# A change to a kernel

A Trainium2 kernel in raw Bass. Each change is traced through the code before it is run; then its result is given, and at the end why.

## The inputs

From the reference program:

~~~python
kernel_name = 'mk_prb_d1_jaxref_r4_a5c8c1'
~~~

The reference program's inputs, by name, type and shape:

~~~text
L0_attn_x: float32 [8, 1024, 256]
L0_attn_Wq: float32 [256, 1024]
L0_attn_bq: float32 [1024]
L0_attn_Wkv: float32 [256, 256]
L0_attn_bkv: float32 [256]
L0_attn_Wo: float32 [1024, 256]
L0_ffn_W_r: float32 [256, 256]
L0_ffn_W_k: float32 [256, 256]
L0_ffn_W_v: float32 [256, 256]
L0_ffn_mu_r: float32 [256]
L0_ffn_mu_k: float32 [256]
~~~

## The kernel

This version passes the check below. Parts that the changes do not touch are left out, as marked.

~~~python
import concourse.bass as bass
from concourse import mybir
from contextlib import ExitStack
B, T, E = 8, 1024, 256
H, D = 8, 128
P = 128
CT = E // P
CHUNK = 256
TPC = CHUNK // P
NC = T // CHUNK
NT = T // P
PAIRS = H // 2
SUB = P // H
STEPS = NT * H
SCALE = float(D) ** -0.5
EPS = 1e-5
MASKED = 1e30
HUGE = 3e38
T_LAG = 6
PV_LAG = 8
V_LAG = 3
F_LAG = (4, 4, 4, 4, 4, 4, 4, 4)
H_LAG = (7, 7, 7, 7, 7, 7, 7, 7)
L_LAG = ((7, 8), (7, 8), (7, 8), (7, 8), (7, 8), (7, 8), (7, 8), (7, 8))
MODE = ("0000", "0000", "1111", "1111", "1111", "1111", "1111", "1111")
SCALED = ()
EARLY = (0, 0, 0, 0, 0, 0, 0, 0)
C_LAG = 2
QTMP = 3
ADDED = 4
ADD_ROW = 4
LEAD = 11
PER = TPC * H
LAST_IT = STEPS + LEAD
SHARED = NT // 2 * H
TURNS = (
# ... lines 37 to 77 left out
WO_AT = (17, 25, 33, 41, 49, 57, 66, 73)
AT = {"stats": (-9, -8, -9, -8),
# ... lines 80 to 88 left out
HALVES = (1, 7, 6, 9, 8, 5, 1, 7, 6, 9, 8, 5, 1, 7, 6, 9, 8, 5, 1, 7, 8, 9, 1, 5, 8, 7, 1, 9, 4, 6, 5, 8, 0, 2, 4, 6, 0, 8, 4, 2, 0, 6, 4, 8, 0, 2, 4, 6, 0, 8, 4, 2, 0, 6, 4, 8, 0, 2, 4, 6, 0, 8, 4, 2)
def fillers():
    at = {it: [] for it in range(LAST_IT)}
    for r in range(NT):
        at[WO_AT[r]].append(("WO", r // TPC, r % TPC))
    for c in range(NC):
        for i, kind, ahead, p in TURNS[c]:
            at[c * PER + i].append((kind, c + ahead, p))
    return at
FILL = fillers()
START = [("XT", 0, 0), ("KV", 0, 0), ("Q", 0, 0), ("KT", 0, 0)] + [("Q", 0, p) for p in range(1, PAIRS)]
def halves_of(s):
    return HALVES[s], 1 if s < SHARED else 2
def turns_of(s):
    return int(MODE[s // H][s % H // 2])
def turned(s):
    return s % 2 < turns_of(s)
def packed(s):
    return s >= H and s % H < 2
def sign(s):
    return -1.0 if turned(s) else 1.0
def summed_by_dma(s):
    return turned(s) and not packed(s) and s // H >= ADD_ROW
def zeroed(s):
    return (s + 1) % 2 * SUB
def turned_before(s):
    j, n = halves_of(s)
    found = []
    for half in range(j, j + n):
        back = 1
        while not halves_of((s - back) % STEPS)[0] <= half < sum(halves_of((s - back) % STEPS)):
            back += 1
        if turned((s - back) % STEPS):
            found.append((TURNED.index((s - back) % STEPS), s < back))
    return found
def scaled_by_act(s):
    return s in SCALED and not packed(s)
def width(s):
    return s // H * P + (s % H + 1) * SUB
G_BANK = dict(zip(START, (0, 1, 2, 3, 4, 0, 2)))
for k, u in enumerate([u for it in range(SHARED) for u in FILL[it]]):
    G_BANK[u] = (k + 1) % 3
def turns():
    for it in range(LEAD):
        yield 0, it
    for b in range(B - 1):
        for it in range(LEAD, STEPS):
            yield b, it
        for it in range(LEAD):
            yield b, STEPS + it
            yield b + 1, it
    for it in range(LEAD, LAST_IT):
        yield B - 1, it
def prepared(kind, b, it):
    return [bb * NC + c + 1 for bb in (b, b + 1) for c in range(NC)
            if c * PER + AT[kind][c] + (bb - b) * STEPS == it and bb < B and not absent(bb, c + 1)]
def early(kind):
    return [1] if AT[kind][0] < 0 else []
def absent(b, c):
    return c == NC and b == B - 1
def t_banks(s):
    n = s // H + 1
    return [] if turned(s) else [(k, min(4, n - k)) for k in range(0, n, 4)]
def users_before():
    order = [(None, u) for u in START]
    for b, it in turns():
        if it >= T_LAG and it - T_LAG < STEPS:
            order += [(b, ("T", it - T_LAG, m)) for m in range(len(t_banks(it - T_LAG)))]
        order += [(b, u) for u in FILL[it] if not absent(b, u[1])]
        if SHARED <= it < STEPS:
            order.append((b, ("S", it, 0)))
    last, before = {}, {}
    for b, u in order:
        if u[0] == "S":
            bank = u[1] % 2 + 1
        elif u[0] == "T":
            bank = 3 + (T_FIRST[u[1]] + u[2]) % 2
        else:
            bank = G_BANK.get(u, 0)
        before[b, u] = last.get(bank)
        last[bank] = b, u
    return before
T_FIRST = [sum(len(t_banks(r)) for r in range(s)) for s in range(STEPS + 1)]
T_BODY = T_FIRST[STEPS]
N_FIRST = [sum((r + 1) % 2 + (not scaled_by_act(r)) + packed(r) for r in range(s)) for s in range(STEPS + 1)]
N_BODY = N_FIRST[STEPS]
TURNED = [s for s in range(STEPS) if turned(s)]
SUMMED = [s for s in TURNED if summed_by_dma(s)]
OTHERS = [s for s in TURNED if not summed_by_dma(s)]
FETCHED = [s for s in range(0, STEPS, 2) if turned(s)]
WITHIN = [s for s in FETCHED if packed(s)]
C_FIRST = [sum(1 for r in range(s) if scaled_by_act(r)) for s in range(STEPS + 1)]
BEFORE = users_before()
def build(nc, x_d, wq_d, wkv_d, wo_d, wr_d, wk_d, wv_d, bq_d, bkv_d, mu_d, pet_d, out_d, park_d):
    F, R = mybir.dt.float32, mybir.dt.float32r
    ALU, ACT = mybir.AluOpType, mybir.ActivationFunctionType
    x_v = x_d.rearrange("b (c t p) e -> (b c) p t e", t=TPC, p=P)
    out_v = out_d.rearrange("b (n p) e -> (b n) p e", p=P)
    with ExitStack() as ctx:
        def sb(name, shape, dt=F):
            return ctx.enter_context(nc.sbuf_tensor(name, shape, dt))
        def pb(name, shape):
            return ctx.enter_context(nc.psum_tensor(name, shape, F))
        def sem(name):
            return ctx.enter_context(nc.semaphore(name))
# ... lines 194 to 197 left out
        pt = [sb(f"pt{i}", [P, 2 + i, 2 * NT * P], R) for i in range(2)]
# ... lines 199 to 208 left out
        vn = sb("vn", [P, NT, D], R)
# ... lines 210 to 230 left out
        X = sb("X", [P, 10, T // 2])
# ... lines 232 to 234 left out
        Y = sb("Y", [P, 2, 4, NT, 32])
# ... lines 236 to 238 left out
        pO = pb("pO", [P, 512])
# ... lines 240 to 246 left out
        NAMES = ("wkv", "wq0", "wq1", "wk", "wr", "wv", "wo0", "wo1")
# ... lines 248 to 268 left out
        added = [sem(f"added{i}") for i in range(ADDED)]
        v_ready = sem("v_ready")
        vs_zero = sem("vs_zero")
        x_zero = sem("x_zero")
        vs_loaded = sem("vs_loaded")
        within_lo = sem("within_lo")
        q_sum = sem("q_sum")
# ... lines 276 to 298 left out
        parked = [sem(f"parked{i}") for i in range(2)]
        landed = [sem(f"landed{i}") for i in range(4)]
        scaled = sem("scaled")
        turned_hi = sem("turned_hi")
        turned_lo = sem("turned_lo")
        t_filled = sem("t_filled")
        t_hi = sem("t_hi")
        t_lo = sem("t_lo")
        pv_done = sem("pv_done")
        o_hi = sem("o_hi")
        o_lo = sem("o_lo")
        dve_passed = sem("dve_passed")
        pool_passed = sem("pool_passed")
        STAGE = {"wq0": X[:, 0:CT, :],
# ... lines 313 to 319 left out
        W = {"wq0": [w[:, :, 0:H * D // 2] for w in wq], "wq1": [w[:, :, H * D // 2:H * D] for w in wq],
             "wkv": wkv, "wk": wk, "wr": wr, "wv": wv,
             "wo0": [w[:, 0:H // 2, :] for w in wo], "wo1": [w[:, H // 2:H, :] for w in wo]}
        LATE = {2: ("wr", slice(0, CT)), 6: ("wv", slice(0, CT)),
                8: ("wo0", slice(0, 2)), 9: ("wo0", slice(2, 4)), 10: ("wo1", slice(0, 2)), 11: ("wo1", slice(2, 4))}
        def x_row(s, lo, hi):
            j, n = halves_of(s)
            return X[:, j:j + n, :].rearrange("p h n -> p (h n)")[:, lo:hi]
        def within_no(b, s):
            return b * len(WITHIN) + WITHIN.index(s)
        def turned_no(b, s):
            return b * len(TURNED) + TURNED.index(s)
        def fetched_no(b, s):
            return b * len(FETCHED) + FETCHED.index(s - s % 2)
        def added_no(b, s):
            return b * len(SUMMED) + SUMMED.index(s)
        def lo_no(b, s):
            return b * len(OTHERS) + OTHERS.index(s)
        def pair_no(b, s):
            return b * (STEPS // 2) + s // 2
        def pt_of(i, b, s):
            nk = s // H + 1
            return pt[i][:, pair_no(b, s) % (2 + i), 0:2 * nk * P].rearrange("p (t a k c) -> p t a k c", t=2, a=4, c=32)
        def chunk_no(b, c):
            return 0 if b is None else b * NC + c
        def g_bank(*u):
            k = G_BANK.get(u, 0)
            return pT[k - 3][:, :] if k > 2 else pS[k - 1][:, 1, :] if k else pG[:, :]
        block = ctx.enter_context(nc.Block())
        @block.sync
        def _(sp):
            sp.dma_start(xtok[:, 0, :, :], x_v[0, :, :, :]).then_inc(x_loaded[0], 16)
            def load(name, src):
                sp.dma_start(STAGE[name], src.rearrange("(t p) n -> p t n", p=P)).then_inc(w_loaded[name], 16)
            load("wq0", wq_d[:, 0:H * D // 2])
            load("wq1", wq_d[:, H * D // 2:H * D])
            load("wk", wk_d)
            sp.wait_ge(w_loaded["wq1"], 16)
            sp.dma_start(xtok[:, 1, :, :], x_v[1, :, :, :]).then_inc(x_loaded[1], 16)
            load("wr", wr_d)
            sp.dma_start(pet[:, CHUNK:T], pet_d[:, CHUNK:T]).then_inc(pet_loaded[1], 16)
            load("wv", wv_d)
            wo_v = wo_d.rearrange("(t p) n -> p t n", p=P)
            for i, name in enumerate(("wo0", "wo1")):
                sp.dma_start(STAGE[name], wo_v[:, i * H // 2:(i + 1) * H // 2, :]).then_inc(w_loaded[name], 16)
            for c in range(2, NC):
                sp.dma_start(xtok[:, c, :, :], x_v[c, :, :, :]).then_inc(x_loaded[c], 16)
            def store(b, c, t):
                sp.wait_ge(out_ready, b * NT + c * TPC + t + 1)
                sp.dma_start(out_v[b * NT + c * TPC + t, :, :], xtok[:, c, t, :]).then_inc(stored[c], 16)
            def reload(b, c):
                sp.wait_ge(stored[c], (b + 1) * (16 * TPC))
                sp.dma_start(xtok[:, c, :, :], x_v[b * NC + NC + c, :, :, :]).then_inc(x_loaded[c], 16)
            def park(b, s):
                k, m, nk = turned_no(b, s), fetched_no(b, s), s // H + 1
                t = s % 2
                sp.wait_ge(turned_ready, k + 1)
                if m >= 4:
                    sp.wait_ge(landed[m % 4], 64 * (m // 4))
                sp.dma_start(park_d[m % 4, t, :, :, 0:nk * 32],
                             Y[:, k % 2, :, 0:nk, :].rearrange("p a k c -> p a (k c)")).then_inc(parked[k % 2], 16)
            def fetch(b, s):
                g, m, nk = pair_no(b, s), fetched_no(b, s), s // H + 1
                tiles = turns_of(s)
                for t in range(tiles):
                    k = turned_no(b, s + t)
                    sp.wait_ge(parked[k % 2], 16 * (k // 2 + 1))
                if g >= 3:
                    sp.wait_ge(pv_done, g - 2)
                for q in range(4):
                    rows = pt[1][32 * q:32 * (q + 1), g % 3, 0:tiles * nk * P].bitcast(F)
                    sp.dma_start(rows.rearrange("r (x n) -> r x n", n=nk * 32),
                                 park_d[m % 4, 0:tiles, :, q, 0:nk * 32].rearrange("t (a r) n -> r (t a) n", a=4)
                                 ).then_inc(landed[m % 4], 16)
            def stack(b, c):
                n = b * NC + c
                sp.wait_ge(v_ready, n + 1)
                if n:
                    sp.wait_ge(pv_done, (n * TPC - 1) * PAIRS + 1)
                tiles = slice(c * TPC, (c + 1) * TPC)
                sp.wait_ge(v_neg, n + 1)
                for q, part in enumerate((v[0], vn, v[1])):
                    sp.dma_start(vs[32 * q:32 * (q + 1), :, :].bitcast(F), part[0:32, tiles, :].bitcast(F)
                                 ).then_inc(vs_loaded, 16)
            for b, it in turns():
                if it < STEPS and it % PER == (2 if it >= PER else 11):
                    stack(b, it // PER)
                for s in FETCHED:
                    if s + F_LAG[s // H] == it:
                        fetch(b, s)
                if it - V_LAG in TURNED:
                    park(b, it - V_LAG)
                for r in [r for r in range(NT) if min(WO_AT[r] + 1, LAST_IT - 1) == it]:
# ... lines 413 to 416 left out
            for c in range(NC):
                sp.wait_ge(stored[c], 16 * TPC * B)
        @block.gpsimd
        def _(pool):
            nc.gpsimd.memset(ident[:, :], 0.0).then_inc(consts, 1)
            nc.gpsimd.memset(half[:, :], -0.5).then_inc(consts, 1)
            nc.gpsimd.memset(mask[:, :], 0.0).then_inc(consts, 1)
            pool.wait_ge(consts, 3)
            nc.gpsimd.affine_select(out=ident[:, :], in_=ident[:, :], compare_op=ALU.not_equal, fill=1.0,
                                    base=0, pattern=[[-1, P]], channel_multiplier=1).then_inc(consts, 1)
# ... lines 427 to 439 left out
            def inv_std(n):
                pool.wait_ge(var_ready, n + 1)
                nc.gpsimd.tensor_tensor(rstd[:, :], vare[:, :], half[:, :], ALU.pow).then_inc(rstd_ready, 1)
            def split_xt(n):
                pool.wait_ge(xnt_ready, n + 1)
                nc.gpsimd.tensor_tensor(xt[1][:, :, :], xnt[:, :, 1:CHUNK + 1],
                                        xt[0][:, :, :].bitcast(F), ALU.subtract).then_inc(xt_ready, 1)
            def split_v(n, c):
                pool.wait_ge(v_hi, n + 1)
                tiles = slice(c * TPC, (c + 1) * TPC)
                nc.gpsimd.tensor_tensor(v[1][:, tiles, :], kv[:, 0, :].rearrange("p (t n) -> p t n", t=TPC), v[0][:, tiles, :].bitcast(F),
                                        ALU.subtract).then_inc(v_ready, 1)
            def split_q(n, slot, p, i, count=1):
                pool.wait_ge(q_hi, n * PAIRS + p + 1)
                h = 2 * p + i
                nc.gpsimd.tensor_tensor(qt[1][:, slot, :, h, :],
                                        qtmp[:, p % QTMP, i, :].rearrange("p (t q) -> p t q", q=SUB),
                                        qt[0][:, slot, :, h, :].bitcast(F), ALU.subtract).then_inc(q_ready, count)
            def split_both(n, slot, p):
                pool.wait_ge(q_hi, n * PAIRS + p + 1)
                nc.gpsimd.tensor_tensor(qt[1][:, slot, :, 2 * p:2 * p + 2, :].rearrange("p t i q -> p i t q"),
                                        qtmp[:, p % QTMP, :, :].rearrange("p i (t q) -> p i t q", q=SUB),
                                        qt[0][:, slot, :, 2 * p:2 * p + 2, :].bitcast(F).rearrange("p t i q -> p i t q"),
                                        ALU.subtract).then_inc(q_ready, 2)
            def split_mix(n, which):
                pool.wait_ge(mix_hi, 2 * n + which + 1)
                nc.gpsimd.tensor_tensor(mh[1][:, :, :], mix[:, :, :], mh[0][:, :, :].bitcast(F),
                                        ALU.subtract).then_inc(mix_split, 1)
            def turn(b, it):
                for s in [s for s in TURNED if s - s % 2 + L_LAG[s // H][s % 2] == it]:
                    whole = s // H + 1 - packed(s)
                    pool.wait_ge(turned_hi, fetched_no(b, s) + 1)
                    low, high = [pt_of(i, b, s)[:, s % 2, :, 0:whole, :].rearrange("p a k c -> p a (k c)") for i in (1, 0)]
                    if summed_by_dma(s):
                        k = added_no(b, s)
                        pool.dma_start(low.bitcast(F), high.bitcast(F), accum_op=ALU.add).then_inc(added[k % ADDED], 16)
                    else:
                        nc.gpsimd.tensor_tensor(low, low.bitcast(F), high.bitcast(F), ALU.add).then_inc(turned_lo, 1)
                for kind, c, p in FILL[it - 1] if it else []:
                    if absent(b, c):
                        continue
                    if kind == "Q":
                        split_both(chunk_no(b, c), c % 2, p)
                    elif kind == "KT" and c < NC:
                        split_v(chunk_no(b, c), c)
                s = it - 2
                if 0 <= s < STEPS:
                    w = width(s)
                    j = halves_of(s)[0]
                    pool.wait_ge(rec_ready, b * STEPS + s + 1)
                    pool.sem_inc(pool_passed, 1)
                    if packed(s):
                        own = (s % H + 1) * SUB
                        last = x_row(s, s // H * P, (s // H + 1) * P).rearrange("p (i n) -> p i n", i=4)
                        if own < 2 * SUB:
                            nc.gpsimd.memset(last[:, :, own:2 * SUB], 0.0).then_inc(normed, 1)
                        nc.gpsimd.tensor_scalar(last[:, 1:4, 0:own], last[:, 0:1, 0:own].broadcast_to((P, 3, own)),
                                                rec[:, j:j + 1], sign(s), ALU.mult, ALU.mult).then_inc(normed, 1)
                        pool.wait_ge(normed, b * N_BODY + N_FIRST[s + 1] - 1)
                    elif zeroed(s):
                        nc.gpsimd.memset(x_row(s, w, w + zeroed(s)), 0.0).then_inc(normed, 1)
                    if not scaled_by_act(s):
                        nc.gpsimd.tensor_scalar(x_row(s, 0, w), x_row(s, 0, w), rec[:, j:j + 1], sign(s),
                                                ALU.mult, ALU.mult).then_inc(normed, 1)
                for kind, c, p in FILL[it]:
                    if absent(b, c):
                        continue
                    if kind == "XT":
                        split_xt(chunk_no(b, c))
                c, i = it // PER, it % PER
                if it < STEPS:
                    for m in prepared("inv", b, it):
                        inv_std(m)
                    if i == AT["mixr_out"][c]:
                        split_mix(chunk_no(b, c), 1)
                    if i == AT["ka_out"][c]:
                        pool.wait_ge(ka_hi, b * NC + c + 1)
                        nc.gpsimd.tensor_tensor(kh[1][:, :, :], ka[:, :, :], kh[0][:, :, :].bitcast(F),
                                                ALU.subtract).then_inc(ka_split, 1)
                    if i == AT["mixk_out"][c] and not absent(b, c + 1):
                        split_mix(chunk_no(b, c + 1), 0)
                elif it == STEPS + 8 and not absent(b, NC):
                    split_v(chunk_no(b, NC), 0)
# ... lines 523 to 538 left out
        def _(act):
# ... lines 540 to 544 left out
            def weight_hi(name, tiles):
                act.wait_ge(w_loaded[name], 16)
                nc.scalar.copy(W[name][0][:, tiles, :], STAGE[name][:, tiles, :]).then_inc(w_hi[name], 1)
# ... lines 548 to 565 left out
            def kt_out(b, c):
                act.wait_ge(kv_ready, 2 * chunk_no(b, c) + 1)
                k0 = (c % NC) * CHUNK
                nc.scalar.activation(kt[0][:, k0:k0 + CHUNK], kv[:, 0, :], ACT.Copy, scale=-1.0
                                     ).then_inc(kt_hi, 1)
            def v_out(b, c):
                act.wait_ge(v_turned, chunk_no(b, c) + 1)
                if chunk_no(b, c) >= NC:
                    act.wait_ge(vs_loaded, 48 * (chunk_no(b, c) - NC + 1))
                tiles = slice((c % NC) * TPC, (c % NC + 1) * TPC)
                nc.scalar.copy(v[0][:, tiles, :], kv[:, 0, :].rearrange("p (t n) -> p t n", t=TPC)).then_inc(v_hi, 1)
                nc.scalar.activation(vn[:, tiles, :], kv[:, 0, :].rearrange("p (t n) -> p t n", t=TPC), ACT.Copy,
                                     scale=-1.0).then_inc(v_neg, 1)
            def q_out(b, c, p):
                act.wait_ge(q_sum, (chunk_no(b, c) * PAIRS + p) * 2 + 2)
                nc.scalar.copy(qt[0][:, c % 2, :, 2 * p:2 * p + 2, :].rearrange("p t i q -> p i t q"),
                               qtmp[:, p % QTMP, :, :].rearrange("p i (t q) -> p i t q", q=SUB)).then_inc(q_hi, 1)
            def mix_before(n, which):
                if which or n:
                    act.wait_ge(mix_split, 2 * n + which)
                for t in range(CT):
                    m = (1 - which) * CT + t
                    nc.scalar.activation(mix[:, t, :], xnt[:, t, 0:CHUNK], ACT.Copy,
                                         scale=omu[:, m:m + 1]).then_inc(prev_ready, 1)
            def mix_out(n, which):
                if which:
                    act.wait_ge(filled["FK"], n + 1)
                elif n:
                    act.wait_ge(filled["FR"], n)
                act.wait_ge(mix_ready, (2 * n + which + 1) * CT)
                nc.scalar.copy(mh[0][:, :, :], mix[:, :, :]).then_inc(mix_hi, 1)
            def turn(b, it):
                for s in [s for s in FETCHED if s + H_LAG[s // H] == it]:
                    m = fetched_no(b, s)
                    if b or s // 2 > 1:
                        act.wait_ge(pv_done, pair_no(b, s) - 1)
                    act.wait_ge(landed[m % 4], 64 * (m // 4 + 1))
                    high, raw = [pt_of(i, b, s)[:, 0:turns_of(s), :, :, :].rearrange("p t a k c -> p (t a k c)")
                                 for i in (0, 1)]
                    nc.scalar.activation(high, raw.bitcast(F), ACT.Copy, scale=-1.0).then_inc(turned_hi, 1)
                s = it - T_LAG
                if 0 <= s < STEPS:
# ... lines 608 to 668 left out
                if 0 <= first < STEPS and first % 2 == 0:
                    pair = first // 2
                    act.wait_ge(pv_done, b * (STEPS // 2) + pair + 1)
                    q0 = first % H * SUB
                    if q0 == 0 and not (b == 0 and pair == 0):
                        act.wait_ge(filled["WO"], b * NT + first // H)
                    nc.scalar.copy(ot[0][:, :, q0:q0 + 2 * SUB].rearrange("p h (t q) -> p t h q", t=2),
                                   pO[:, 0:2 * P].rearrange("p (t h q) -> p t h q", t=2, h=H)).then_inc(o_hi, 1)
                s = it - 1
                if 0 <= s < STEPS:
                    w = width(s)
# ... lines 680 to 702 left out
        def _(dve):
            def norm_stats(n):
                slot = n % NC
                dve.wait_ge(x_loaded[slot], 16 * (n // NC + 1))
                for t in range(TPC):
                    nc.vector.bn_stats(stats[:, t, :], xtok[:, slot, t, :]).then_inc(bn_done, 1)
                dve.wait_ge(bn_done, n * 2 * TPC + TPC)
                if n:
                    dve.wait_ge(xn_ready, n * TPC)
                dve.sem_inc(dve_passed, 1)
                for t in range(TPC):
                    nc.vector.bn_aggr(mv[:, t, :], stats[:, t, :]).then_inc(bn_done, 1)
                dve.wait_ge(bn_done, n * 2 * TPC + 2 * TPC)
                nc.vector.tensor_scalar_add(vare[:, :], mv[:, :, 1], EPS).then_inc(var_ready, 1)
            def norm_apply(n):
                if n:
                    dve.wait_ge(filled["XT"], n)
                dve.wait_ge(rstd_ready, n + 1)
                for t in range(TPC):
                    nc.vector.scalar_tensor_tensor(xn[:, t, :], xtok[:, n % NC, t, :], mv[:, t, 0:1],
                                                   rstd[:, t:t + 1].broadcast_to((P, E)),
                                                   ALU.subtract, ALU.mult).then_inc(xn_ready, 1)
# ... lines 725 to 739 left out
            def kt_out(b, c):
                dve.wait_ge(kt_hi, chunk_no(b, c) + 1)
                k0 = (c % NC) * CHUNK
                nc.vector.scalar_tensor_tensor(kt[1][:, k0:k0 + CHUNK], kv[:, 0, :], -1.0,
                                               kt[0][:, k0:k0 + CHUNK].bitcast(F), ALU.mult, ALU.subtract
                                               ).then_inc(kt_ready, 1)
                dve.wait_ge(filled["KT"], chunk_no(b, c) + 1)
                dve.wait_ge(kt_ready, chunk_no(b, c) + 1)
                nc.vector.tensor_copy(kv[:, 0, :], g_bank("KT", c, 0)[:, 0:CHUNK]).then_inc(v_turned, 1)
            def q_out(b, c, p):
# ... lines 750 to 757 left out
                for i in range(2):
                    h = 2 * p + i
                    nc.vector.scalar_tensor_tensor(qtmp[:, p % QTMP, i, :],
                                                   g_bank("Q", c, p)[:, i * CHUNK:(i + 1) * CHUNK], bq[:, h:h + 1],
                                                   pet[:, t0:t0 + CHUNK], ALU.add, ALU.add).then_inc(q_sum, 1)
            def token_mix(n, which):
                n = 2 * n + which
                x_now = xnt[:, :, 1:CHUNK + 1]
                dve.wait_ge(prev_ready, n * CT + CT)
                for t in range(CT):
                    m = (1 - which) * CT + t
                    nc.vector.scalar_tensor_tensor(mix[:, t, :], x_now[:, t, :], mu[:, m:m + 1], mix[:, t, :],
                                                   ALU.mult, ALU.add).then_inc(mix_ready, 1)
            nc.vector.memset(vs[96:P, :, :].bitcast(F), 0.0).then_inc(vs_zero, 1)
            nc.vector.memset(X[:, 6:9, 0:E], 0.0).then_inc(x_zero, 1)
            nc.vector.memset(X[:, 9, P:E], 0.0).then_inc(x_zero, 1)
            norm_stats(0)
            nc.vector.memset(xnt[:, :, 0:1], 0.0).then_inc(xnt_zero, 1)
            def weight_lo(name, tiles, done=1):
                dve.wait_ge(w_hi[name], done)
                nc.vector.tensor_tensor(W[name][1][:, tiles, :], STAGE[name][:, tiles, :],
                                        W[name][0][:, tiles, :].bitcast(F), ALU.subtract).then_inc(w_lo[name], 1)
            def split_first(p):
                dve.wait_ge(q_hi, p + 1)
                nc.vector.tensor_tensor(qt[1][:, 0, :, 2 * p, :],
                                        qtmp[:, p % QTMP, 0, :].rearrange("p (t q) -> p t q", q=SUB),
                                        qt[0][:, 0, :, 2 * p, :].bitcast(F), ALU.subtract).then_inc(q_first, 1)
# ... lines 785 to 787 left out
            nc.vector.tensor_reduce(mask[:, T - SUB:T], steps_of.rearrange("p h c -> p c h"),
                                    mybir.AxisListType.X, ALU.max).then_inc(tri_ready, 1)
            dve.wait_ge(xt_first, 1)
            nc.vector.tensor_tensor(xt[1][:, :, :], g_bank("XT", 0, 0).rearrange("p (t n) -> p t n", t=CT),
# ... lines 792 to 813 left out
            def turn(b, it):
                s = it - 2
                if 0 <= s < STEPS:
                    j = halves_of(s)[0]
                    dve.wait_ge(exp_done, b * STEPS + s + 1)
                    nc.vector.reciprocal(rec[:, j:j + 1], total[:, j:j + 1]).then_inc(rec_ready, 1)
                s = it - V_LAG
                if s in TURNED:
                    nk = s // H + 1
                    k = turned_no(b, s)
                    dve.wait_ge(normed, b * N_BODY + N_FIRST[s + 1])
                    if scaled_by_act(s):
                        dve.wait_ge(scaled, b * C_FIRST[STEPS] + C_FIRST[s + 1])
                    if k >= 2:
                        dve.wait_ge(parked[k % 2], 16 * (k // 2))
                    nc.vector.transpose(Y[:, k % 2, :, 0:nk, :].rearrange("p a k c -> p k a c"),
                                        x_row(s, 0, nk * P).rearrange("p (k a c) -> p k a c", a=4, c=32)
                                        ).then_inc(turned_ready, 1)
                s = it - T_LAG
                for w in [w for w in WITHIN if w + H_LAG[w // H] + 1 == it]:
                    dve.wait_ge(turned_hi, fetched_no(b, w) + 1)
                    within, raw = [pt_of(i, b, w)[32:64, 0:turns_of(w), :, w // H, :] for i in (0, 1)]
                    nc.vector.tensor_tensor(within, raw.bitcast(F), within.bitcast(F), ALU.add).then_inc(within_lo, 1)
                if 0 <= s < STEPS:
                    for m, (k, nk) in enumerate(t_banks(s)):
                        u = T_FIRST[s] + m
# ... lines 840 to 846 left out
                        if whole < nk:
                            within = high[32:64, s // H, :, :]
                            last = nc.vector.tensor_tensor(within, within.bitcast(F),
                                                           pT[u % 2][32:64, whole * P:nk * P].rearrange("p (a c) -> p a c", a=4),
                                                           ALU.subtract)
                        last.then_inc(t_lo, 1)
                for kind, c, p in FILL[it]:
                    if absent(b, c):
# ... lines 855 to 891 left out
                if 0 <= first < STEPS and first % 2 == 0:
                    pair = first // 2
                    dve.wait_ge(o_hi, b * (STEPS // 2) + pair + 1)
                    q0 = first % H * SUB
                    o_out = [o[:, :, q0:q0 + 2 * SUB].rearrange("p h (t q) -> p t h q", t=2) for o in ot]
                    nc.vector.tensor_tensor(o_out[1], pO[:, 0:2 * P].rearrange("p (t h q) -> p t h q", t=2, h=H),
                                            o_out[0].bitcast(F), ALU.subtract).then_inc(o_lo, 1)
                s = it
                if s < STEPS:
# ... lines 901 to 925 left out
        def _(pe):
            PASSES = ((0, 0), (0, 1), (1, 0))
            def product(out, terms, start=True, stop=True):
                n = len(terms) * len(PASSES)
                k = 0
                for a, m in terms:
                    for i, j in PASSES:
                        last = nc.tensor.matmul(out, a[i], m[j], start=start and k == 0, stop=stop and k == n - 1)
                        k += 1
                return last
# ... lines 936 to 1018 left out
            def turn(b, it):
                first_row = b == 0
                s = it - T_LAG
                if 0 <= s < STEPS and not turned(s):
# ... lines 1023 to 1025 left out
                    for m, (k, nk) in enumerate(t_banks(s)):
# ... lines 1027 to 1029 left out
                        for i in range(nk):
                            last = nc.tensor.transpose(pT[u % 2][:, i * P:(i + 1) * P],
                                                       x_row(s, (k + i) * P, (k + i + 1) * P), ident[:, :])
                        last.then_inc(t_filled, 1)
                for u in FILL[it]:
                    if u[0] == "WO":
# ... lines 1036 to 1040 left out
                if 0 <= part < STEPS:
                    pair = part // 2
                    nk = part // H + 1
                    plain = nk - packed(2 * pair)
                    summed = pO[:, 0:2 * P].rearrange("p (t a c) -> p t a c", t=2, a=4)
                    work = [(k, i, j) for i, j in ((0, 0), (1, 0), (0, 1)) for k in range(plain)]
                    early = EARLY[nk - 1] * plain
                    for n in range(early, len(work)) if part % 2 else range(early):
                        k, i, j = work[n]
                        if n == 0:
                            if pair % (PER // 2) == 0:
                                pe.wait_ge(v_ready, b * NC + part // PER + 1)
                                pe.wait_ge(v_neg, b * NC + part // PER + 1)
                            if pair or not first_row:
                                pe.wait_ge(o_lo, b * (STEPS // 2) + pair)
                            if turned(2 * pair):
                                pe.wait_ge(turned_hi, fetched_no(b, part) + 1)
                            for s in (2 * pair + 1, 2 * pair):
                                if not turned(s):
                                    pe.wait_ge(t_hi, b * T_BODY + T_FIRST[s + 1])
                        if n == 2 * plain:
                            for s in (2 * pair + 1, 2 * pair):
                                if turned(s):
                                    if summed_by_dma(s):
                                        pe.wait_ge(added[added_no(b, s) % ADDED], 16 * (added_no(b, s) // ADDED + 1))
                                    else:
                                        pe.wait_ge(turned_lo, lo_no(b, s) + 1)
                                else:
                                    pe.wait_ge(t_lo, b * T_BODY + T_FIRST[s + 1])
                        own = (part % H // 2 + 1) * 2 * SUB if k == nk - 1 else P
                        last = nc.tensor.matmul(summed, (vn if j else v[i])[0:own, k, :],
                                                pt_of(j, b, part)[0:own, :, :, k, :],
                                                start=n == 0, stop=n == 3 * nk - 1)
                    if part % 2:
                        if packed(2 * pair):
                            pe.wait_ge(vs_loaded, 48 * (b * NC + part // PER + 1))
                            if 2 * pair in WITHIN:
                                pe.wait_ge(within_lo, within_no(b, 2 * pair) + 1)
                            last = nc.tensor.matmul(summed, vs[:, part // H % TPC, :],
                                                    pt_of(0, b, part)[:, :, :, nk - 1, :],
                                                    start=False, stop=True)
                        last.then_inc(pv_done, 1)
                s = it
                if s < STEPS:
# ... lines 1085 to 1107 left out
            def keep_busy(n):
                for i in range(n):
                    nc.tensor.transpose(pO[:, 0:P], ident[:, :], ident[:, :])
# ... lines 1111 to 1130 left out
def _positions():
    import numpy as np
    pos = np.arange(T, dtype=np.float32)[:, None]
    inv = np.exp(np.float32(-np.log(10000.0)) * np.arange(0, D, 2, dtype=np.float32) / np.float32(D))
    ang = (pos * inv.astype(np.float32)[None, :]).astype(np.float32)
    pe = np.zeros((T, D), np.float32)
    pe[:, 0::2] = np.sin(ang)
    pe[:, 1::2] = np.cos(ang)
    return pe
def kernel(L0_attn_x, L0_attn_Wq, L0_attn_bq, L0_attn_Wkv, L0_attn_bkv, L0_attn_Wo, L0_ffn_W_r, L0_ffn_W_k,
# ... lines 1141 to 1160 left out
    args = [nc.dram_tensor(name + "_dram", a.shape, mybir.dt.from_np(a.dtype), kind="ExternalInput").ap()
            for name, a in arrays.items()]
    out = nc.dram_tensor("out_dram", (B, T, E), mybir.dt.float32, kind="ExternalOutput").ap()
    park = nc.dram_tensor("park_dram", (4, 2, P, 4, T // 4), mybir.dt.float32, kind="Internal").ap()
    build(nc, *args, out, park)
    r = run_bass_kernel_spmd(nc, [{name + "_dram": a for name, a in arrays.items()}], core_ids=[0])
    return r.results[0]["out_dram"]
~~~

## The check

Each version is built for the chip and then run in the instruction-level simulator with its race detector on. The run must end, and the outputs must be finite and agree with the reference within bounds. A version can fail by a data race, a semaphore race, a deadlock, NaN or inf, wrong values, a read of memory that it has not written, or a refusal by the build. The simulator fills memory that was never written with NaN and refuses most reads of bytes that still belong to an earlier tile.

## Change 1, to the kernel above

~~~diff
--- before.py
+++ after.py
@@ -19,16 +19,15 @@
 T_LAG = 6
 PV_LAG = 8
 V_LAG = 3
-F_LAG = (4, 4, 4, 4, 4, 4, 4, 4)
-H_LAG = (7, 7, 7, 7, 7, 7, 7, 7)
-L_LAG = ((7, 8), (7, 8), (7, 8), (7, 8), (7, 8), (7, 8), (7, 8), (7, 8))
-MODE = ("0000", "0000", "1111", "1111", "1111", "1111", "1111", "1111")
+F_LAG = ((4, 4),) * 8
+H_LAG = ((7, 7),) * 6 + ((6, 6),) * 2
+L_LAG = ((7, 7),) * 6 + ((6, 6),) * 2
+W_LAG = ((8, 8),) * 6 + ((9, 7),) * 2
+MODE = ("0000", "0000", "1111", "1111", "1111", "1111", "2222", "2222")
 SCALED = ()
-EARLY = (0, 0, 0, 0, 0, 0, 0, 0)
 C_LAG = 2
 QTMP = 3
 ADDED = 4
-ADD_ROW = 4
 LEAD = 11
 PER = TPC * H
 LAST_IT = STEPS + LEAD
@@ -108,9 +107,9 @@
 def sign(s):
     return -1.0 if turned(s) else 1.0
 def summed_by_dma(s):
-    return turned(s) and not packed(s) and s // H >= ADD_ROW
+    return turns_of(s) == 2 and s % 2 == 0
 def zeroed(s):
-    return (s + 1) % 2 * SUB
+    return P - (s % H + 1) * SUB
 def turned_before(s):
     j, n = halves_of(s)
     found = []
@@ -170,13 +169,13 @@
     return before
 T_FIRST = [sum(len(t_banks(r)) for r in range(s)) for s in range(STEPS + 1)]
 T_BODY = T_FIRST[STEPS]
-N_FIRST = [sum((r + 1) % 2 + (not scaled_by_act(r)) + packed(r) for r in range(s)) for s in range(STEPS + 1)]
+N_FIRST = [sum((SUB * 2 if packed(r) else P) > (r % H + 1) * SUB for r in range(s))
+           + sum((not scaled_by_act(r)) + packed(r) for r in range(s)) for s in range(STEPS + 1)]
 N_BODY = N_FIRST[STEPS]
 TURNED = [s for s in range(STEPS) if turned(s)]
 SUMMED = [s for s in TURNED if summed_by_dma(s)]
 OTHERS = [s for s in TURNED if not summed_by_dma(s)]
-FETCHED = [s for s in range(0, STEPS, 2) if turned(s)]
-WITHIN = [s for s in FETCHED if packed(s)]
+WITHIN = [s for s in TURNED if packed(s)]
 C_FIRST = [sum(1 for r in range(s) if scaled_by_act(r)) for s in range(STEPS + 1)]
 BEFORE = users_before()
 def build(nc, x_d, wq_d, wkv_d, wo_d, wr_d, wk_d, wv_d, bq_d, bkv_d, mu_d, pet_d, out_d, park_d):
@@ -269,7 +268,6 @@
         added = [sem(f"added{i}") for i in range(ADDED)]
         v_ready = sem("v_ready")
         vs_zero = sem("vs_zero")
-        x_zero = sem("x_zero")
         vs_loaded = sem("vs_loaded")
         within_lo = sem("within_lo")
         q_sum = sem("q_sum")
@@ -329,8 +327,6 @@
             return b * len(WITHIN) + WITHIN.index(s)
         def turned_no(b, s):
             return b * len(TURNED) + TURNED.index(s)
-        def fetched_no(b, s):
-            return b * len(FETCHED) + FETCHED.index(s - s % 2)
         def added_no(b, s):
             return b * len(SUMMED) + SUMMED.index(s)
         def lo_no(b, s):
@@ -339,7 +335,11 @@
             return b * (STEPS // 2) + s // 2
         def pt_of(i, b, s):
             nk = s // H + 1
-            return pt[i][:, pair_no(b, s) % (2 + i), 0:2 * nk * P].rearrange("p (t a k c) -> p t a k c", t=2, a=4, c=32)
+            runs = "p (t a k c) -> p t a k c" if i or turns_of(s) == 2 else "p (k t a c) -> p t a k c"
+            return pt[i][:, pair_no(b, s) % (2 + i), 0:2 * nk * P].rearrange(runs, t=2, a=4, c=32)
+        def sums(b, pair):
+            j = (b * (STEPS // 2) + pair) % 2
+            return pO[:, j * 2 * P:(j + 1) * 2 * P]
         def chunk_no(b, c):
             return 0 if b is None else b * NC + c
         def g_bank(*u):
@@ -371,26 +371,23 @@
                 sp.wait_ge(stored[c], (b + 1) * (16 * TPC))
                 sp.dma_start(xtok[:, c, :, :], x_v[b * NC + NC + c, :, :, :]).then_inc(x_loaded[c], 16)
             def park(b, s):
-                k, m, nk = turned_no(b, s), fetched_no(b, s), s // H + 1
-                t = s % 2
+                k, nk = turned_no(b, s), s // H + 1
                 sp.wait_ge(turned_ready, k + 1)
-                if m >= 4:
-                    sp.wait_ge(landed[m % 4], 64 * (m // 4))
-                sp.dma_start(park_d[m % 4, t, :, :, 0:nk * 32],
+                if k >= 4:
+                    sp.wait_ge(landed[k % 4], 64 * (k // 4))
+                sp.dma_start(park_d[k % 4, :, :, 0:nk * 32],
                              Y[:, k % 2, :, 0:nk, :].rearrange("p a k c -> p a (k c)")).then_inc(parked[k % 2], 16)
             def fetch(b, s):
-                g, m, nk = pair_no(b, s), fetched_no(b, s), s // H + 1
-                tiles = turns_of(s)
-                for t in range(tiles):
-                    k = turned_no(b, s + t)
-                    sp.wait_ge(parked[k % 2], 16 * (k // 2 + 1))
+                k, g, nk = turned_no(b, s), pair_no(b, s), s // H + 1
+                sp.wait_ge(parked[k % 2], 16 * (k // 2 + 1))
                 if g >= 3:
                     sp.wait_ge(pv_done, g - 2)
+                t = s % 2
                 for q in range(4):
-                    rows = pt[1][32 * q:32 * (q + 1), g % 3, 0:tiles * nk * P].bitcast(F)
-                    sp.dma_start(rows.rearrange("r (x n) -> r x n", n=nk * 32),
-                                 park_d[m % 4, 0:tiles, :, q, 0:nk * 32].rearrange("t (a r) n -> r (t a) n", a=4)
-                                 ).then_inc(landed[m % 4], 16)
+                    rows = pt[1][32 * q:32 * (q + 1), g % 3, t * nk * P:(t + 1) * nk * P].bitcast(F)
+                    sp.dma_start(rows.rearrange("r (a n) -> r a n", a=4),
+                                 park_d[k % 4, :, q, 0:nk * 32].rearrange("(a r) n -> r a n", a=4)
+                                 ).then_inc(landed[k % 4], 16)
             def stack(b, c):
                 n = b * NC + c
                 sp.wait_ge(v_ready, n + 1)
@@ -404,9 +401,8 @@
             for b, it in turns():
                 if it < STEPS and it % PER == (2 if it >= PER else 11):
                     stack(b, it // PER)
-                for s in FETCHED:
-                    if s + F_LAG[s // H] == it:
-                        fetch(b, s)
+                for s in [s for s in TURNED if s + F_LAG[s // H][s % 2] == it]:
+                    fetch(b, s)
                 if it - V_LAG in TURNED:
                     park(b, it - V_LAG)
                 for r in [r for r in range(NT) if min(WO_AT[r] + 1, LAST_IT - 1) == it]:
@@ -466,10 +462,10 @@
                 nc.gpsimd.tensor_tensor(mh[1][:, :, :], mix[:, :, :], mh[0][:, :, :].bitcast(F),
                                         ALU.subtract).then_inc(mix_split, 1)
             def turn(b, it):
-                for s in [s for s in TURNED if s - s % 2 + L_LAG[s // H][s % 2] == it]:
-                    whole = s // H + 1 - packed(s)
-                    pool.wait_ge(turned_hi, fetched_no(b, s) + 1)
-                    low, high = [pt_of(i, b, s)[:, s % 2, :, 0:whole, :].rearrange("p a k c -> p a (k c)") for i in (1, 0)]
+                for s in [s for s in TURNED if s + L_LAG[s // H][s % 2] == it]:
+                    whole = s // H + 1 - (packed(s) and not summed_by_dma(s))
+                    pool.wait_ge(turned_hi, turned_no(b, s) + 1)
+                    low, high = [pt_of(i, b, s)[:, s % 2, :, 0:whole, :] for i in (1, 0)]
                     if summed_by_dma(s):
                         k = added_no(b, s)
                         pool.dma_start(low.bitcast(F), high.bitcast(F), accum_op=ALU.add).then_inc(added[k % ADDED], 16)
@@ -595,13 +591,12 @@
                 act.wait_ge(mix_ready, (2 * n + which + 1) * CT)
                 nc.scalar.copy(mh[0][:, :, :], mix[:, :, :]).then_inc(mix_hi, 1)
             def turn(b, it):
-                for s in [s for s in FETCHED if s + H_LAG[s // H] == it]:
-                    m = fetched_no(b, s)
+                for s in [s for s in TURNED if s + H_LAG[s // H][s % 2] == it]:
+                    k = turned_no(b, s)
                     if b or s // 2 > 1:
                         act.wait_ge(pv_done, pair_no(b, s) - 1)
-                    act.wait_ge(landed[m % 4], 64 * (m // 4 + 1))
-                    high, raw = [pt_of(i, b, s)[:, 0:turns_of(s), :, :, :].rearrange("p t a k c -> p (t a k c)")
-                                 for i in (0, 1)]
+                    act.wait_ge(landed[k % 4], 64 * (k // 4 + 1))
+                    high, raw = [pt_of(i, b, s)[:, s % 2, :, :, :] for i in (0, 1)]
                     nc.scalar.activation(high, raw.bitcast(F), ACT.Copy, scale=-1.0).then_inc(turned_hi, 1)
                 s = it - T_LAG
                 if 0 <= s < STEPS:
@@ -673,7 +668,7 @@
                     if q0 == 0 and not (b == 0 and pair == 0):
                         act.wait_ge(filled["WO"], b * NT + first // H)
                     nc.scalar.copy(ot[0][:, :, q0:q0 + 2 * SUB].rearrange("p h (t q) -> p t h q", t=2),
-                                   pO[:, 0:2 * P].rearrange("p (t h q) -> p t h q", t=2, h=H)).then_inc(o_hi, 1)
+                                   sums(b, pair).rearrange("p (t h q) -> p t h q", t=2, h=H)).then_inc(o_hi, 1)
                 s = it - 1
                 if 0 <= s < STEPS:
                     w = width(s)
@@ -769,8 +764,6 @@
                     nc.vector.scalar_tensor_tensor(mix[:, t, :], x_now[:, t, :], mu[:, m:m + 1], mix[:, t, :],
                                                    ALU.mult, ALU.add).then_inc(mix_ready, 1)
             nc.vector.memset(vs[96:P, :, :].bitcast(F), 0.0).then_inc(vs_zero, 1)
-            nc.vector.memset(X[:, 6:9, 0:E], 0.0).then_inc(x_zero, 1)
-            nc.vector.memset(X[:, 9, P:E], 0.0).then_inc(x_zero, 1)
             norm_stats(0)
             nc.vector.memset(xnt[:, :, 0:1], 0.0).then_inc(xnt_zero, 1)
             def weight_lo(name, tiles, done=1):
@@ -830,10 +823,15 @@
                                         x_row(s, 0, nk * P).rearrange("p (k a c) -> p k a c", a=4, c=32)
                                         ).then_inc(turned_ready, 1)
                 s = it - T_LAG
-                for w in [w for w in WITHIN if w + H_LAG[w // H] + 1 == it]:
-                    dve.wait_ge(turned_hi, fetched_no(b, w) + 1)
-                    within, raw = [pt_of(i, b, w)[32:64, 0:turns_of(w), :, w // H, :] for i in (0, 1)]
-                    nc.vector.tensor_tensor(within, raw.bitcast(F), within.bitcast(F), ALU.add).then_inc(within_lo, 1)
+                for w in [w for w in WITHIN if w + W_LAG[w // H][w % 2] == it]:
+                    within, low = [pt_of(i, b, w)[32:64, w % 2, :, w // H, :] for i in (0, 1)]
+                    if summed_by_dma(w):
+                        k = added_no(b, w)
+                        dve.wait_ge(added[k % ADDED], 16 * (k // ADDED + 1))
+                        nc.vector.tensor_copy(within, low.bitcast(F)).then_inc(within_lo, 1)
+                    else:
+                        dve.wait_ge(turned_hi, turned_no(b, w) + 1)
+                        nc.vector.tensor_tensor(within, low.bitcast(F), within.bitcast(F), ALU.add).then_inc(within_lo, 1)
                 if 0 <= s < STEPS:
                     for m, (k, nk) in enumerate(t_banks(s)):
                         u = T_FIRST[s] + m
@@ -894,7 +892,7 @@
                     dve.wait_ge(o_hi, b * (STEPS // 2) + pair + 1)
                     q0 = first % H * SUB
                     o_out = [o[:, :, q0:q0 + 2 * SUB].rearrange("p h (t q) -> p t h q", t=2) for o in ot]
-                    nc.vector.tensor_tensor(o_out[1], pO[:, 0:2 * P].rearrange("p (t h q) -> p t h q", t=2, h=H),
+                    nc.vector.tensor_tensor(o_out[1], sums(b, pair).rearrange("p (t h q) -> p t h q", t=2, h=H),
                                             o_out[0].bitcast(F), ALU.subtract).then_inc(o_lo, 1)
                 s = it
                 if s < STEPS:
@@ -1042,21 +1040,20 @@
                     pair = part // 2
                     nk = part // H + 1
                     plain = nk - packed(2 * pair)
-                    summed = pO[:, 0:2 * P].rearrange("p (t a c) -> p t a c", t=2, a=4)
+                    summed = sums(b, pair).rearrange("p (t a c) -> p t a c", t=2, a=4)
                     work = [(k, i, j) for i, j in ((0, 0), (1, 0), (0, 1)) for k in range(plain)]
-                    early = EARLY[nk - 1] * plain
-                    for n in range(early, len(work)) if part % 2 else range(early):
+                    for n in range(len(work)) if part % 2 else ():
                         k, i, j = work[n]
                         if n == 0:
                             if pair % (PER // 2) == 0:
                                 pe.wait_ge(v_ready, b * NC + part // PER + 1)
                                 pe.wait_ge(v_neg, b * NC + part // PER + 1)
-                            if pair or not first_row:
-                                pe.wait_ge(o_lo, b * (STEPS // 2) + pair)
-                            if turned(2 * pair):
-                                pe.wait_ge(turned_hi, fetched_no(b, part) + 1)
+                            if b * (STEPS // 2) + pair >= 2:
+                                pe.wait_ge(o_lo, b * (STEPS // 2) + pair - 1)
                             for s in (2 * pair + 1, 2 * pair):
-                                if not turned(s):
+                                if turned(s):
+                                    pe.wait_ge(turned_hi, turned_no(b, s) + 1)
+                                else:
                                     pe.wait_ge(t_hi, b * T_BODY + T_FIRST[s + 1])
                         if n == 2 * plain:
                             for s in (2 * pair + 1, 2 * pair):
@@ -1067,15 +1064,15 @@
                                         pe.wait_ge(turned_lo, lo_no(b, s) + 1)
                                 else:
                                     pe.wait_ge(t_lo, b * T_BODY + T_FIRST[s + 1])
-                        own = (part % H // 2 + 1) * 2 * SUB if k == nk - 1 else P
-                        last = nc.tensor.matmul(summed, (vn if j else v[i])[0:own, k, :],
-                                                pt_of(j, b, part)[0:own, :, :, k, :],
+                        last = nc.tensor.matmul(summed, (vn if j else v[i])[:, k, :],
+                                                pt_of(j, b, part)[:, :, :, k, :],
                                                 start=n == 0, stop=n == 3 * nk - 1)
                     if part % 2:
                         if packed(2 * pair):
                             pe.wait_ge(vs_loaded, 48 * (b * NC + part // PER + 1))
-                            if 2 * pair in WITHIN:
-                                pe.wait_ge(within_lo, within_no(b, 2 * pair) + 1)
+                            for s in (2 * pair + 1, 2 * pair):
+                                if s in WITHIN:
+                                    pe.wait_ge(within_lo, within_no(b, s) + 1)
                             last = nc.tensor.matmul(summed, vs[:, part // H % TPC, :],
                                                     pt_of(0, b, part)[:, :, :, nk - 1, :],
                                                     start=False, stop=True)
@@ -1161,7 +1158,7 @@
     args = [nc.dram_tensor(name + "_dram", a.shape, mybir.dt.from_np(a.dtype), kind="ExternalInput").ap()
             for name, a in arrays.items()]
     out = nc.dram_tensor("out_dram", (B, T, E), mybir.dt.float32, kind="ExternalOutput").ap()
-    park = nc.dram_tensor("park_dram", (4, 2, P, 4, T // 4), mybir.dt.float32, kind="Internal").ap()
+    park = nc.dram_tensor("park_dram", (4, P, 4, T // 4), mybir.dt.float32, kind="Internal").ap()
     build(nc, *args, out, park)
     r = run_bass_kernel_spmd(nc, [{name + "_dram": a for name, a in arrays.items()}], core_ids=[0])
     return r.results[0]["out_dram"]
~~~

### Trace

1. Hunks in order.
 - Constants: lags become per-parity tuples. `W_LAG` is new, rows 6 and 7 get mode "2222", and `EARLY` and `ADD_ROW` go.
 - `summed_by_dma`, `zeroed`, `N_FIRST`, `WITHIN`: which steps use the accumulating DMA, how many X columns are zeroed, and the `normed` counts.
 - `x_zero` and its two memsets of X go; `fetched_no` goes.
 - `pt_of`: pt[0] gets layout `(k t a c)` unless both steps of the pair are turned.
 - `sums`: pO is split into columns 0:256 and 256:512.
 - `park`/`fetch`: one transfer per turned step; `park_d` loses its pair axis; `landed[k % 4]`.
 - Pool, ACT and DVE turned work: one operation per step, and a within-tile path for DMA sums.
 - ACT and DVE output copies read `sums(b, pair)`.
 - PE: full 128-partition operands, an `o_lo` wait one pair looser, per-step `turned_hi` and `within_lo` waits.

2. Zeroing. Step 0 has width 16 and `zeroed` = 112, so columns 0:128 are all written. Step 10 (row 1, s%H = 2) has width 176 and zeroes 80, ending at 256. Step 15 has zeroed = 0. `N_FIRST` counts a memset when 128 > own, the same test as nonzero `zeroed`. A packed step counts one only when own = 16, matching `if own < 2 * SUB`. With that memset when own = 16, its three spread pieces plus the scaled block cover the last tile. Removing the initial memsets therefore leaves no NaN columns in the tiles read. Whether staged weights still occupy X columns depends on left-out STAGE lines; the verdict does not use them.

3. Are full-height matmul operands initialized? `(vn if j else v[i])[:, k, :]` reads whole V tiles. `v_out` writes all partitions of v[0] and vn, and `split_v` writes v[1]. The pt rows beyond `own` now hold transposes of explicit zeros. A packed pair excludes its last tile through `plain`. This closes.

4. pt layouts. For nk = 7 both forms occupy 2*7*128 = 1792 columns. In mode 1 or 0, pt[0] is `(k t a c)`. ACT, Pool and PE use the same named view, so elements correspond. pt[1] remains `(t a k c)`. Fetch writes `t*nk*P:(t+1)*nk*P`, exactly the t slice. The plain transpose path has left-out lines; its visible `high[32:64, s // H, :, :]` only indexes a view.

5. Parking semaphores. In mode 1, k = 0 is step 16: DVE turns it at iteration 19, SP parks it, and it is fetched at 20. Fetch waits `parked[0] >= 16`; four DMAs raise `landed[0]` to 64, which ACT awaits. At k = 4, park waits `landed[0] >= 64` before reusing slot 0. For consecutive steps 48 and 49, DMAs alternate `parked` semaphores. Reuse of Y follows `dve.wait_ge(parked[k % 2], 16 * (k // 2))`, so increments of separate rounds cannot mix. The last step, 63, parks at 66 and fetches at 67, within the 75-iteration body.

6. Is pt reuse late enough? Fetch of pair g waits `pv_done >= g - 2`, so pair g-3, the last occupant of its pt[1] slot, has completed. ACT waits `pv_done >= g - 1`, so pair g-2 has finished with pt[0]. For g = 24, ACT runs at 54 and 55 while PE finishes pair 22 at 53. No cycle appears.

7. DMA sums. Step 48 has summed = true, whole = 7 and both views [128, 4, 7, 32], fp32 on the Pool queue. The Trainium skill's DMA page puts accumulation on SWDGE, and this DMA is issued there. Its destination was landed before `turned_hi`. For step 48 DVE waits `added` before copying low rows 32:64 into pt[0]. Could the DMA still be reading the high rows then? The full-count wait closes that.
 Step 49 excludes the final tile from the Pool sum, and DVE handles its within part. DVE does 49 at 56 and 48 at 57, opposite to `within_no` order. PE waits first for 49's number + 1, which requires both increments. This also closes. Reuse of `added[k % 4]` four sums later is separated by `pv_done`.

8. Signs. X is negated, raw is -p, high is +rounded p, and raw + high is minus the low part. PE pairs j = 1 with vn, restoring the sign. The DMA copy places the same quantity in rows 32:64 as the `tensor_tensor` branch. Values agree.

9. pO overwrites. Pair g uses half g%2. PE waits `o_lo >= g - 1`, so pair g-2's DVE read is complete before its bytes are overwritten. `start=True` clears written-bits over the whole bank, but pair g-1's matmul group has already ended because PE runs matmuls in order. Neither bytes nor accumulation are damaged.

10. Does anything separate the bank's accesses? pO is `[P, 512]` fp32, 2048 bytes per partition, exactly one bank. For pair 1, PE has no `o_lo` wait at all; for pair 2 it waits only `o_lo >= 1`. ACT copies pair 1 after `pv_done >= 2`, then DVE reads it after `o_hi >= 2`. PE can start pair 2 in columns 0:256 with `o_lo = 1` while ACT or DVE reads columns 256:512 on the same partitions. The old wait `o_lo >= pair` closed this.

11. Could other waits supply the order? PE pair g runs at iteration 2g+9. Its `turned_hi` wait covers ACT work up to iteration 2g+7: step 2g at +7, or step 2g+1 at +6. A plain step's `t_hi` belongs near 2g+7. The `turned_lo` and `t_lo` producers do not follow the pair g-1 `o_lo` through any printed wait, and PE waits for `within_lo` only before a pair's last matmul. The exact iteration of the output copies is left out, but data dependence places them after PE pair g-1 at 2g+7. WO waits can order row ends, not each mid-row pair. No printed line orders the reads of g-1 before matmul g.
 The PSUM page of the Trainium skill says a TensorE write and another engine's read in one bank × quadrant collide even at disjoint columns, and that the hardware does not arbitrate.

12. Forecast: the fault met first is a PSUM bank conflict on pO between PE and the ACT or DVE output read. The unordered pair is visible in the code. Actual overlap depends on timing, since PE also has score and transpose work between pairs, so a pass stays possible if only coinciding accesses are reported. The rest of the rewritten pipeline closes.

Verdict before the run: it fails with a data race (chance of passing: 46 in 100).

### Result

The version failed with a data race.

~~~text
PsumBankConflict: PSUM bank conflict (core 0): PE WRITE(pO) and the earlier Activation READ(pO) both use PSUM bank 6, partitions 0-31, and nothing orders them: the earlier instruction is Activation instruction #50 and engine PE is only synchronized with Activation instructions through #49.
Prior Instruction I-6164 : ACT TensorCopy wait:S[pv_done]>=1 out=[dt.float32r@ot0_set:[[1024, 128], [16, 2], [128, 8], [1, 16]]] in=[dt.float32@pO_set:[[512, 128], [1, 256]]]  update:S[o_hi]++1
Current Instruction I-17873 :  PE Matmult wait:S[t_hi]>=3 out=[dt.float32@pO_set+256:[[512, 128], [1, 256]]] in=[dt.float32r@pt0_set+2048:[[4096, 128], [1, 256]], dt.float32r@v0_set:[[1024, 128], [1, 128]]] start_tensor_calc=True stop_tensor_calc=False tile_size=(128, 128) tile_position=(0, 0) 
  Fi
~~~

## Trying a fix

Steps 10 and 11 found this fault. The write at `pO_set+256` is pair 1; the earlier read, Activation #50 behind `pv_done>=1`, is pair 0's copy. The loosened `o_lo` guard gives pair 1 no wait. Both halves share bank 6, so `o_lo >= pair` must return for every pair after the first.

~~~diff
--- before.py
+++ after.py
@@ -1049,6 +1049,6 @@
                                 pe.wait_ge(v_ready, b * NC + part // PER + 1)
                                 pe.wait_ge(v_neg, b * NC + part // PER + 1)
-                            if b * (STEPS // 2) + pair >= 2:
-                                pe.wait_ge(o_lo, b * (STEPS // 2) + pair - 1)
+                            if pair or not first_row:
+                                pe.wait_ge(o_lo, b * (STEPS // 2) + pair)
                             for s in (2 * pair + 1, 2 * pair):
                                 if turned(s):
~~~

Pair g now starts after `o_lo >= g`. That increment follows DVE's read of pair g-1, which itself follows ACT's read through `o_hi`, so neither read can meet the PE write in the bank. The same count stood at the same place in the passing kernel, so a deadlock is unlikely. The first fault stopped the run at pair 1, so the rewritten turned rows, the wider zeroing of X and the DMA sums remain the main risk. Chance of passing: 77 in 100.

The patched version passed the check.

The run confirms that the `o_lo` wait before every pair after the first removes the conflict, and that the turned rows, the zeroing and the DMA sums bring no further report; the patched version was not run on a chip. It cures the fault with no more order than one bank needs. It gives up the overlap of a pair's first matmul with the output reads of the pair before, so the two halves of `sums` no longer buy that overlap.

## Why change 1 failed

The rule that decides is on the Trainium skill's PSUM page: bank × quadrant counts, and disjoint columns do not help. The page measured a TensorE write against a ScalarE read. Before the change, `pe.wait_ge(o_lo, b * (STEPS // 2) + pair)` protected these lines, since `o_lo` follows `o_hi` and so orders both reads.

On a chip, an actual overlap raises `PSUM_COLLISION` (status 1004) and mostly gives wrong read data. The overlap itself is likely in some pair, not run.

The trace in hindsight. The forecast was right. Step 10 decided it: "For pair 1, PE has no `o_lo` wait at all", combined with pO being exactly one bank. Step 11's "covers ACT work up to iteration 2g+7" holds: in rows 2 to 5 only the even step 2g is turned (mode "1111"), at lag 7, and in rows 6 and 7 step 2g+1 is turned at lag 6. The failing pair is in row 0, gated by `t_hi`. Step 12's doubt about reporting only coinciding accesses is settled: the message objects because "nothing orders them". The exact iteration of the output copies is in left-out lines, and step 11 placed them by the data dependence alone. The first result shows that, for pair 0, no left-out line orders the ACT copy before the next pair's matmul. The patched version's pass agrees with step 12 that the rest of the pipeline closes.

To carry over. When a PSUM accumulator is split into two halves so that a wait can be loosened, compute whether both halves share a bank. If they do, each TensorE write must still be ordered against the ScalarE and VectorE accesses to the other half in the same quadrants.
